# A change to a kernel

A Trainium2 kernel in raw Bass. Each change is traced through the code before it is run; then its result is given, and at the end why.

## The inputs

From the reference program:

~~~python
kernel_name = 'mk_conv_preact_d2_conv_nchw256_r4_c53013'
~~~

The reference program's inputs, by name, type and shape:

~~~text
x: float32 [4, 64, 24, 24]
L0_conv_w_off: float32 [18, 64, 3, 3]
L0_conv_b_off: float32 [18]
L0_conv_w_def: float32 [64, 64, 3, 3]
L0_conv_b_def: float32 [64]
L1_conv_w_off: float32 [27, 64, 3, 3]
L1_conv_b_off: float32 [27]
L1_conv_w: float32 [64, 64, 3, 3]
L1_conv_b: float32 [64]
L1_conv_gamma: float32 [64]
L1_conv_beta: float32 [64]
~~~

## The kernel

This version passes the check below. Parts that the changes do not touch are left out, as marked.

~~~python
from contextlib import ExitStack
import numpy as np
import concourse.bass as bass
from concourse import mybir
F32, F16, I32 = mybir.dt.float32, mybir.dt.float16, mybir.dt.int32
ALU = mybir.AluOpType
ACT = mybir.ActivationFunctionType
AX = mybir.AxisListType
B, C, H, W = 4, 64, 24, 24
HW = H * W
TAPS = 9
LAYERS = 2
PAIRS = B // 2
STAGES = LAYERS * PAIRS
HALF = HW // 2
PADW = W + 2
BANK = 512
GN_EPS = 1e-5
ROWS = 5
REACH = 2
SPAN = ROWS * W
BLOCKS = -(-H // ROWS)
BIG = 32.0
OFF = 27
NOFF = 2 * TAPS
OFF_LANES = 68
PX, BY, ONE, LO, PY = 27, 28, 31, 32, 59
MLO = 64
MASK_LANES = MLO + OFF
YLO = 64
YROWS = 2 * YLO
THIRD = 8
UNITS = STAGES * 3
UPX = THIRD * W
WINDOWS = THIRD + 2
SLOT = TAPS * W
CHUNKS = 4
AHEAD = 2
Y_AHEAD = 3
X_AHEAD = 4
XA_BUFS = 5
RING = 4
def first(t):
    return min(max(t - REACH, 0), H - ROWS)
def taps_of(w):
    rows = [ky for ky in range(3) if 0 <= w - ky < THIRD]
    return 3 * rows[0], 3 * rows[-1] + 3
CHUNK_WINDOWS = [(0, 8, 1, 9), (2, 3), (4, 5), (6, 7)]
CHUNK_AT = {0: 0, 1: 1, 2: 2, 3: 3}
W_AT = {5: (0, 1), 6: (2, 3), 7: (4, 5), 8: (6, 7, 8)}
def head():
    return [("stats", 0), ("aggr", 0), ("norm", 0), ("normed", 0), ("xt", (0, 0)), ("xt", (0, 1)), ("conv", (0, 0, 5)),
            ("stats", 1), ("aggr", 1), ("norm", 1), ("normed", 1), ("conv", (0, 5, 9)), ("offsets", 0),
            ("split", (0, 0, 4)), ("conv", (1, 0, 5)), ("y", (0, 0))]
def plan():
    at = {g: [] for g in range(-TAPS - X_AHEAD, UNITS * TAPS)}
    def put(g, name, arg):
        at[g].append((name, arg))
    def rows(m, j, g):
        put(g, "y", (m, j))
        rows_out(m, j, g + 1)
    def rows_out(m, j, g):
        if m >= PAIRS:
            put(g, "mask", (m, j))
        put(g, "y high", (m, j))
        put(g, "y low", (m, j))
    rows_out(0, 0, -13)
    put(-13, "conv", (1, 5, 9))
    put(-11, "largest", 0)
    put(-10, "flag", 0)
    put(-9, "xt", (1, 0))
    put(-8, "xt", (1, 1))
    put(-7, "offsets", 1)
    put(-4, "split", (1, 0, 1))
    put(-3, "split", (1, 1, 2))
    put(-2, "split", (1, 2, 3))
    put(-1, "split", (1, 3, 4))
    put(0, "largest", 1)
    put(1, "flag", 1)
    for j in range(3):
        for m in range(STAGES):
            if m or j:
                rows(m, j, 27 * (m - 1) + 13 + 9 * j)
    for m in range(PAIRS, STAGES):
        g = 27 * (m - 1)
        put(g, "aggr", m)
        put(g + 1, "norm", m)
        put(g + 2, "normed", m)
        put(g + 3, "xt", (m, 0))
        put(g + 4, "xt", (m, 1))
        for i, t0, t1 in ((3, 0, 1), (4, 1, 4), (5, 4, 5), (6, 5, 6), (7, 6, 7), (8, 7, 8), (9, 8, 9)):
            put(g + i, "conv", (m, t0, t1))
        put(g + 9, "offsets", m)
        put(g + 10, "split", (m, 0, 2))
        put(g + 11, "split", (m, 2, 4))
        put(g + 11, "sigmoid", m)
        put(g + 12, "mask split", (m, 0, 2))
        put(g + 13, "mask split", (m, 2, 4))
        put(g + 15, "largest", m)
        put(g + 16, "flag", m)
    g = 27 * (STAGES - 1)
    put(g, "final mean", 0)
    put(g + 1, "final var", 0)
    put(g + 2, "final out", 0)
    return at
PLAN = plan()
def sampled(g, ahead):
    n = g + TAPS + ahead
    return n if 0 <= n < UNITS * TAPS else None
def per_step(*samples):
    yield from head()
    for g, parts in PLAN.items():
        for name, ahead in samples:
            if (n := sampled(g, ahead)) is not None:
                yield name, n
        yield from parts
        if g % 27 == 26 and g > 0:
            yield "stage end", g // 27
def numbered(program, names):
    jobs, by = {}, []
    for name, arg in program:
        if name == "stage end":
            by.append(len(jobs))
        elif name in names:
            jobs[name, arg] = len(jobs)
    return jobs, by
BY_ACT, BY_DVE = ("x", "xt", "y"), ("s", "norm", "flag", "mask")
FILL, _ = numbered(per_step(("x", X_AHEAD), ("s", Y_AHEAD)), BY_ACT + BY_DVE)
ACT_TAKE, ACT_TAKES_BY = numbered(per_step(("x", X_AHEAD)), BY_ACT)
DVE_TAKE, DVE_TAKES_BY = numbered(per_step(("s", AHEAD)), BY_DVE)
IN_BANK = {r: job for job, r in FILL.items()}
JOB = {("conv", m): m for m in range(STAGES)}
JOB |= {(f"final {name}", p): STAGES + 2 * p + i for p in range(PAIRS) for i, name in enumerate(("mean", "var"))}
def constants():
    q_row, q_col = np.arange(SPAN) // W, np.arange(SPAN) % W
    ex = np.zeros((128, TAPS, 128), np.float16)
    ef = np.zeros((128, TAPS, 128), np.float16)
    em = np.zeros((128, TAPS, 128), np.float16)
    sel = np.zeros((128, TAPS, 128), np.float16)
    ey = np.zeros((128, 2, YLO), np.float16)
    my = np.zeros((128, 2, YLO), np.float16)
    for k in range(TAPS):
        rows = slice(ROWS * k, ROWS * (k + 1))
        ex[[2 * k + 1, LO + 2 * k + 1, PX], k, 0:SPAN] = 1
        ex[ONE, k, 0:SPAN] = k % 3 - 1 - q_col
        ef[[2 * k, LO + 2 * k, PY], k, 0:SPAN] = 1
        ef[ONE, k, 0:SPAN] = k // 3 - 1 - q_row
        em[[NOFF + k, MLO + NOFF + k], k, 0:SPAN] = 1
        ey[[2 * k, LO + 2 * k, BY + k // 3], :, rows] = 1
        ey[ONE, :, rows] = -np.arange(ROWS)
        my[[NOFF + k, MLO + NOFF + k], :, rows] = 1
        for part in range(2):
            for i in range(ROWS):
                sel[part * YLO + k * ROWS + i, k, 0:SPAN] = q_row == i
    soon = np.concatenate([a.reshape(128, -1) for a in (ey, my, ex, sel)], 1)
    late = np.concatenate([a.reshape(128, -1) for a in (ef, em)], 1)
    at = np.arange(128)
    same = at[:, None] // 2 == at[None, :] // 2
    ident = np.eye(128, dtype=np.float32)
    pair = np.where(same, 0.5, 0).astype(np.float32)
    diff = np.where(same, -0.5, 0).astype(np.float32) + ident
    block = np.where(at[:, None] // C == at[None, :] // C, 1 / C, 0).astype(np.float32)
    full = np.concatenate([ident, pair, diff, block], 1)
    low = (at >= YLO).astype(np.float32)
    cols = np.concatenate([low[:, None], np.tile(-ROWS * np.arange(BLOCKS, dtype=np.float32), (128, 1))], 1)
    p = np.arange(HW)
    r = p // W
    pos = np.stack([p % W] + [r + ky - 1 - np.clip(r + ky - 1 - REACH, 0, H - ROWS) for ky in range(3)] + [np.ones(HW), r])
    return soon, late, full, cols, np.repeat(pos.astype(np.float16)[:, None], 2, 1)
def build(nc, x, w_off, w_def, vecs, c_soon, c_late, c_full, c_pos, out):
    ctx = ExitStack()
    with ctx:
        def sb(name, shape, dt=F32):
            return ctx.enter_context(nc.sbuf_tensor(name, shape, dt))
        def sem(name):
            return ctx.enter_context(nc.semaphore(name))
        x_l = sb("x_l", [128, PAIRS, HW])
        x_mid = sb("x_mid", [128, PAIRS, HW])
        xn = [sb(f"xn{i}", [128, HW]) for i in range(2)]
        xpad = [sb(f"xpad{i}", [128, PADW * PADW]) for i in range(2)]
        xpad_v = [v[:, :].rearrange("p (h w) -> p h w", h=PADW) for v in xpad]
        w_o = [sb(f"w_o{l}", [128, TAPS, 64]) for l in range(LAYERS)]
        w_d = [sb(f"w_d{l}", [128, TAPS, 128]) for l in range(LAYERS)]
        vec = sb("vec", [128, 12])
        soon = sb("soon", [128, 2 * YROWS + 2 * TAPS * 128], F16)
        late = sb("late", [128, 2 * TAPS * 128], F16)
        full = sb("full", [128, 4 * 128])
        b_off = [vec[:, l:l + 1] for l in range(LAYERS)]
        b_def = [vec[:, 2 + l:3 + l] for l in range(LAYERS)]
        gamma, beta = vec[:, 4:5], vec[:, 5:6]
        low_y = vec[0:YROWS, 6:7]
        ident, pair_m, diff_m, block_m = (full[:, 128 * i:128 * (i + 1)] for i in range(4))
        def tables(v):
            return v.rearrange("p (k q) -> p k q", k=TAPS)
        ey, my = soon[:, 0:YROWS], soon[:, YROWS:2 * YROWS]
        ex = tables(soon[:, 2 * YROWS:2 * YROWS + TAPS * 128])
        sel = tables(soon[:, 2 * YROWS + TAPS * 128:])
        ef, em = tables(late[:, 0:TAPS * 128]), tables(late[:, TAPS * 128:])
        bn = sb("bn", [128, STAGES + PAIRS, 3, 6])
        chan = sb("chan", [128, STAGES, 2])
        group = sb("group", [128, STAGES, 3])
        gsq = sb("gsq", [128, STAGES])
        gvar = sb("gvar", [128, STAGES])
# ... lines 204 to 212 left out
        flag = sb("flag", [1, STAGES], I32)
        pos = [sb(f"pos{i}", [OFF_LANES, 2, HW], F16) for i in range(2)]
# ... lines 215 to 217 left out
        ya = sb("ya", [YROWS, 2 * UPX])
        yu = sb("yu", [YROWS, 2 * UPX])
        ym = sb("ym", [YROWS, 2 * UPX])
        yh = sb("yh", [YROWS, 2 * UPX], F16)
        ytent = [sb(f"ytent{i}", [YROWS, 2, UPX], F16) for i in range(2)]
        xa = sb("xa", [SPAN, XA_BUFS, 2 * UPX])
        s = [sb(f"s{i}", [SPAN, WINDOWS + THIRD, SLOT]) for i in range(2)]
        val = [sb(f"val{i}", [128, WINDOWS, SLOT]) for i in range(2)]
        zeros = sb("zeros", [1, HALF], F16)
        y = sb("y", [128, PAIRS, HW])
        fin = sb("fin", [128, PAIRS, 8])
        res = sb("res", [128, PAIRS, HW])
        g_ex, g_ef, g_em = (sb(n, [128, 128], F16) for n in ("g_ex", "g_ef", "g_em"))
# ... lines 231 to 233 left out
        ring = ctx.enter_context(nc.psum_tensor("ring", [128, RING, BANK], F32))
        ib, xb = ring[:, 0:2, :], ring[:, 2:4, :]
        vb = ctx.enter_context(nc.psum_tensor("vb", [128, 2, BANK], F32))
        ob = ctx.enter_context(nc.psum_tensor("ob", [128, 2, BANK], F32))
# ... lines 238 to 249 left out
        off_ready, omax_ready, flag_ready = sem("off_ready"), sem("omax_ready"), sem("flag_ready")
        pos_high, pos_low = sem("pos_high"), sem("pos_low")
        sig_ready, mask_high, mask_low = sem("sig_ready"), sem("mask_high"), sem("mask_low")
        yu_ready, yh_ready, ytent_ready = sem("yu_ready"), sem("yh_ready"), sem("ytent_ready")
        ring_full, act_took, dve_took = sem("ring_full"), sem("act_took"), sem("dve_took")
        xu_ready = sem("xu_ready")
        vb_full, val_ready = sem("vb_full"), sem("val_ready")
        sums_full, sums_taken = sem("sums_full"), sem("sums_taken")
        fin_stats, fin_var, fin_rstd, fin_ready = sem("fin_stats"), sem("fin_var"), sem("fin_rstd"), sem("fin_ready")
        relu_ready, res_ready, stored = sem("relu_ready"), sem("res_ready"), sem("stored")
        g_act, g_dve, g_pe, g_sum, g_out = ([sem(f"{n}{m}") for m in range(STAGES)]
                                            for n in ("g_act", "g_dve", "g_pe", "g_sum", "g_out"))
        block = ctx.enter_context(nc.Block())
        def where(m):
            return m // PAIRS, m % PAIRS
        def wait_full(eng, name, arg):
            if (name, arg) in FILL:
                eng.wait_ge(ring_full, FILL[name, arg] + 1)
            else:
                eng.wait_ge(t_full, JOB[name, arg] + 1)
        def wait_taken(eng, name, arg):
            if name in BY_ACT:
                eng.wait_ge(act_took, ACT_TAKE[name, arg] + 1)
            elif name in BY_DVE:
                eng.wait_ge(dve_took, DVE_TAKE[name, arg] + 1)
            else:
                eng.wait_ge(t_free, JOB[name, arg] + 1)
        def bank(name, arg):
            return ring[:, FILL[name, arg] % RING, :]
        def pos_wait(eng, m):
            eng.wait_ge(pos_high, 4 * (m + 1))
            eng.wait_ge(pos_low, 4 * (m + 1))
        def quarters(tile, m):
            for h in range(2):
                for i in range(2):
                    r = 64 * h + 32 * i
                    yield tile[r:r + OFF, :], i, slice(HALF * h, HALF * (h + 1))
        def shifted_wait(eng, m):
            eng.wait_ge(shifted_here[m % 2], 16 * 8 * (m // 2 + 1))
        def halves(v):
            return v.rearrange("p (h c) -> p h c", h=2)
        def g_steps(l):
            return 2 * (1 + BLOCKS + 1), 2 * (1 + l + 2 * BLOCKS), 2 * (1 + l + 2 * BLOCKS) + 1
        def conv_bank(m):
            return sums if m == 1 else tb
        def far(eng, m):
            eng.wait_ge(flag_ready, m + 1)
            return eng.value_load(flag[0:1, m:m + 1], min_val=0, max_val=1) != 0
        @block.sync
        def _(sp):
            def pair_of(a, p):
                return a[2 * p:2 * p + 2].rearrange("i c f -> (i c) f")
            sp.dma_start(x_l[:, 0, :], pair_of(x, 0)).then_inc(x_here[0], 16)
            sp.dma_start(w_o[0][:, :, :], w_off[0]).then_inc(wo_here[0], 16)
            sp.dma_start(x_l[:, 1, :], pair_of(x, 1)).then_inc(x_here[1], 16)
            sp.dma_start(soon[:, :], c_soon).then_inc(soon_here, 16)
            sp.wait_ge(cleared, 3)
            for i in range(2):
                sp.dma_start(pos[i][PX:ONE + 1, :, :], c_pos[0:5]).then_inc(pos_const, 16)
                sp.dma_start(pos[i][PY:PY + 1, :, :], c_pos[5:6]).then_inc(pos_const, 16)
            sp.wait_ge(cleared, 7)
            for l in range(LAYERS):
                for i in range(2):
                    sp.dma_start(w_d[l][64 * i:64 * i + 64, :, 64 * i:64 * i + 64], w_def[l]).then_inc(wd_here[l], 16)
                if l == 0:
                    sp.dma_start(w_o[1][:, :, :], w_off[1]).then_inc(wo_here[1], 16)
            sp.dma_start(late[:, :], c_late).then_inc(late_here, 16)
            def shifts(m):
                wait_taken(sp, "xt", (m, 1))
                for r in range(1, ROWS):
                    n = SPAN - W * r
                    a, b = blk[m % 2], shifted[m % 2]
                    sp.dma_start(b[0:n, :, r - 1, :], a[W * r:SPAN, 0:BLOCKS - 1, :]).then_inc(shifted_here[m % 2], 16)
                    sp.dma_start(b[n:SPAN, :, r - 1, :], a[0:W * r, 1:BLOCKS, :]).then_inc(shifted_here[m % 2], 16)
            for m in range(STAGES):
                shifts(m)
            for p in range(PAIRS):
                sp.wait_ge(res_ready, p + 1)
                sp.dma_start(pair_of(out, p), res[:, p, :]).then_inc(stored, 16)
            sp.wait_ge(stored, 16 * PAIRS)
        @block.gpsimd
        def _(pool):
            nc.gpsimd.memset(minus_half[:, :], -0.5).then_inc(cleared, 1)
            for i in range(2):
                nc.gpsimd.memset(pos[i][:, :, :].bitcast(F32), 0.0).then_inc(cleared, 1)
            for i in range(2):
                nc.gpsimd.memset(xpad[i][:, :], 0.0).then_inc(cleared, 1)
            for l in range(LAYERS):
                nc.gpsimd.memset(w_d[l][:, :, :], 0.0).then_inc(cleared, 1)
            for i in range(2):
                nc.gpsimd.memset(msk[i][:, :, :].bitcast(F32), 0.0).then_inc(cleared, 1)
            nc.gpsimd.memset(zeros[:, :], 0.0).then_inc(cleared, 1)
            def norm(m):
                pool.wait_ge(gvar_ready, m + 1)
                nc.gpsimd.tensor_tensor(rstd[:, m:m + 1], gvar[:, m:m + 1], minus_half[:, :], ALU.pow)\
                    .then_inc(rstd_ready, 1)
            def final_var(p):
                pool.wait_ge(fin_var, p + 1)
                nc.gpsimd.tensor_tensor(fin[:, p, 5:6], fin[:, p, 4:5], minus_half[:, :], ALU.pow).then_inc(fin_rstd, 1)
            def clamp(g):
                if (n := sampled(g, X_AHEAD)) is not None:
                    wait_taken(pool, "x", n)
                    v = xa[:, n % XA_BUFS, :]
                    nc.gpsimd.tensor_scalar(v, v, 1.0, 0.0, ALU.min, ALU.max).then_inc(xu_ready, 1)
            part = {"norm": norm, "final var": final_var}
            pool.wait_ge(cleared, 1)
            for name, a in head():
                if name in part:
                    part[name](a)
            for g, parts in PLAN.items():
                clamp(g)
# ... lines 361 to 365 left out
        def _(act):
            act.dma_start(full[:, :], c_full).then_inc(full_here, 16)
            act.dma_start(vec[:, :], vecs).then_inc(vec_here, 16)
            act.wait_ge(cleared, 1)
            nc.scalar.activation(warm[:, :], minus_half[:, :], ACT.Sigmoid).then_inc(warmed, 1)
            act.wait_ge(vec_here, 16)
            def transposed(a):
                m, i = a
                wait_full(act, "xt", a)
                v = bank("xt", a)
                if i:
                    nc.scalar.activation(blk[m % 2][0:HW - 4 * SPAN, 4, :], v[0:HW - 4 * SPAN, 0:128], ACT.Copy)\
                        .then_inc(act_took, 1)
                else:
                    nc.scalar.activation(blk[m % 2][:, 0:4, :], v[0:SPAN, :].rearrange("q (j c) -> q j c", j=4),
                                         ACT.Copy).then_inc(act_took, 1)
            def normed(m):
                act.wait_ge(xn_ready, m + 1)
                if m < 2:
                    act.wait_ge(cleared, 4 + m)
                else:
                    wait_full(act, "conv", m - 2)
                nc.scalar.activation(xpad_v[m % 2][:, 1:H + 1, 1:W + 1], xn[m % 2][:, :].rearrange("p (h w) -> p h w", h=H),
                                     ACT.Copy).then_inc(xpad_ready, 1)
            def offsets(m):
                l, p = where(m)
                wait_full(act, "conv", m)
                if m:
                    act.wait_ge(pos_low, 4 * m)
                    act.wait_ge(omax_ready, m)
                if m > PAIRS:
                    act.wait_ge(mask_low, 4 * (m - PAIRS))
                nc.scalar.activation(off[:, :], conv_bank(m)[:, 0:HALF], ACT.Identity, bias=b_off[l]).then_inc(t_free, 1)
            def split(a):
                m, q0, q1 = a
                act.wait_ge(cleared, 3)
                act.wait_ge(off_ready, 2 * m + 1)
                for v, i, c in list(quarters(off_h, m))[q0:q1]:
                    nc.scalar.activation(pos[m % 2][0:OFF, i, c], v, ACT.Copy).then_inc(pos_high, 1)
            def sigmoid(m):
                n = m - PAIRS
                wait_taken(act, "conv", m)
                if n:
                    act.wait_ge(mask_low, 4 * n)
                    act.wait_ge(mask_high, 4 * n)
                nc.scalar.activation(sig[:, :], off[:, :], ACT.Sigmoid).then_inc(sig_ready, 1)
                act.wait_ge(sig_ready, 2 * n + 1)
                nc.scalar.activation(sig_h[:, :], sig[:, :], ACT.Copy).then_inc(sig_ready, 1)
            def mask_split(a):
                m, q0, q1 = a
                act.wait_ge(cleared, 9)
                act.wait_ge(sig_ready, 2 * (m - PAIRS) + 2)
                for v, i, c in list(quarters(sig_h, m))[q0:q1]:
                    nc.scalar.activation(msk[m % 2][0:OFF, i, c], v, ACT.Copy).then_inc(mask_high, 1)
            def rows(a):
                m, j = a
                n = 3 * m + j
                wait_full(act, "y", a)
                if n:
                    act.wait_ge(yu_ready, n)
                nc.scalar.activation(ya[:, :], bank("y", a)[0:YROWS, 0:2 * UPX], ACT.Abs).then_inc(act_took, 1)
            def y_high(a):
                m, j = a
                n = 3 * m + j
                if n:
                    act.wait_ge(ytent_ready, n)
                if m < PAIRS:
                    act.wait_ge(yu_ready, n + 1)
                else:
                    wait_taken(act, "mask", a)
                nc.scalar.activation(yh[:, :], (yu if m < PAIRS else ym)[:, :], ACT.Identity, scale=low_y).then_inc(yh_ready, 1)
            def column_distances(g):
                if (n := sampled(g, X_AHEAD)) is not None:
                    wait_full(act, "x", n)
                    if n >= XA_BUFS:
                        wait_taken(act, "s", n - XA_BUFS)
                    nc.scalar.activation(xa[:, n % XA_BUFS, :], bank("x", n)[0:SPAN, 0:2 * UPX], ACT.Abs)\
                        .then_inc(act_took, 1)
            def values(g):
                u, k = divmod(g, TAPS)
                if g < 0 or k not in CHUNK_AT:
                    return
                c = CHUNK_AT[k]
                n = CHUNKS * u + c
                act.wait_ge(vb_full, n + 1)
                if u >= 2:
                    act.wait_ge(sums_full, u - 1)
                v = vb[:, n % 2, 0:2 * SLOT].rearrange("p (w c) -> p w c", w=2)
                d = val[u % 2]
                if c:
                    nc.scalar.activation(d[:, 2 * c:2 * c + 2, :], v, ACT.Copy).then_inc(val_ready, 1)
                else:
                    nc.scalar.activation(d[:, 0:2, 0:6 * W], v[:, :, 0:6 * W], ACT.Copy).then_inc(val_ready, 1)
                    nc.scalar.activation(d[:, THIRD:THIRD + 2, 3 * W:SLOT], v[:, :, 3 * W:SLOT], ACT.Copy)\
                        .then_inc(val_ready, 1)
            def sums_out(u):
                m, j = divmod(u, 3)
                l, p = where(m)
                if l:
                    act.wait_ge(sums_full, u + 1)
                    nc.scalar.activation(y[:, p, UPX * j:UPX * (j + 1)], sums[:, 0:UPX], ACT.Identity, bias=b_def[l])\
                        .then_inc(sums_taken, 1)
            def general(m):
# ... lines 469 to 471 left out
                with act.Fori(0, TAPS) as k:
# ... lines 473 to 477 left out
                    for i in range(2):
                        na1, np1 = na // 2, (np_ - 1) // 2
                        act.wait_ge(g_pe[m], np_ * k + np1 * i + 2)
                        nc.scalar.activation(halves(g_xt[:, :]), xb[0:SPAN, :, 0:HALF], ACT.Abs).then_inc(g_act[m], 1)
                        for j in range(BLOCKS):
                            act.wait_ge(g_pe[m], np_ * k + np1 * i + 3 + l + 2 * j)
                            if i or j:
                                act.wait_ge(g_dve[m], nd * k + (nd // 2) * i + 1 + l + 2 * j)
                            nc.scalar.activation(halves(g_yt[:, :]), ib[0:SPAN, :, 0:HALF], ACT.Abs,
                                                 bias=vec[0:SPAN, 7 + j:8 + j]).then_inc(g_act[m], 1)
                        act.wait_ge(g_pe[m], np_ * k + np1 * i + 2 + l + 2 * BLOCKS)
                        r = slice(64 * i, 64 * i + 64)
# ... lines 490 to 493 left out
                        .then_inc(g_out[m], 1)
                act.wait_ge(g_out[m], 1)
            def final_out(p):
                act.wait_ge(fin_ready, p + 1)
                nc.scalar.activation(res[:, p, :], y[:, p, :], ACT.Relu, scale=fin[:, p, 6:7], bias=fin[:, p, 7:8])\
                    .then_inc(relu_ready, 1)
            part = {"normed": normed, "xt": transposed, "offsets": offsets, "split": split, "sigmoid": sigmoid, "mask split": mask_split, "y": rows, "y high": y_high, "final out": final_out}
            for name, a in head():
                if name in part:
                    part[name](a)
            for g, parts in PLAN.items():
                column_distances(g)
                values(g)
# ... lines 507 to 516 left out
        def _(dve):
            count = [0]
            def then(ins):
                count[0] += 1
                ins.then_inc(dve_c, 1)
                dve.wait_ge(dve_c, count[0])
            def stats(m):
                dve.wait_ge(x_here[m], 16)
                for i in range(3):
                    nc.vector.bn_stats(bn[:, m, i, :], x_l[:, m, UPX * i:UPX * (i + 1)]).then_inc(dve_c, 1)
                    count[0] += 1
            def aggr(m):
                dve.wait_ge(dve_c, count[0])
                nc.vector.bn_aggr(chan[:, m, :], bn[:, m, :, :]).then_inc(stats_ready, 1)
            def norm(m):
                wait_full(dve, "norm", m)
                nc.vector.tensor_copy(group[:, m, :], bank("norm", m)[:, 0:3]).then_inc(dve_took, 1)
                wait_taken(dve, "norm", m)
                then(nc.vector.tensor_tensor(gsq[:, m:m + 1], group[:, m, 2:3], group[:, m, 2:3], ALU.mult))
                nc.vector.tensor_scalar(gvar[:, m:m + 1], group[:, m, 1:2], gsq[:, m:m + 1], GN_EPS, ALU.add, ALU.add)\
                    .then_inc(gvar_ready, 1)
            def source(m):
                return (x_mid if m >= PAIRS else x_l)[:, m % PAIRS, :]
            def normed(m):
                dve.wait_ge(rstd_ready, m + 1)
                if m >= 2:
                    dve.wait_ge(xpad_ready, m - 1)
                    wait_full(dve, "xt", (m - 2, 1))
                nc.vector.tensor_scalar(xn[m % 2][:, :], source(m), group[:, m, 0:1], rstd[:, m:m + 1], ALU.subtract, ALU.mult)\
                    .then_inc(xn_ready, 1)
            def split(a):
                m, q0, q1 = a
                if q0 == 0:
                    wait_taken(dve, "conv", m)
                    if m:
                        dve.wait_ge(pos_high, 4 * m)
                    nc.vector.tensor_scalar(off_h[:, :], off[:, :], -BIG, BIG, ALU.max, ALU.min).then_inc(off_ready, 1)
                    nc.vector.tensor_scalar(off_c[:, :], off[:, :], -BIG, BIG, ALU.max, ALU.min).then_inc(off_ready, 1)
                    dve.wait_ge(off_ready, 2 * m + 2)
                for (v, i, c), (high, _, _) in list(zip(quarters(off_c, m), quarters(off_h, m)))[q0:q1]:
                    nc.vector.tensor_tensor(pos[m % 2][LO:LO + OFF, i, c], v, high, ALU.subtract).then_inc(pos_low, 1)
            def mask_split(a):
                m, q0, q1 = a
                dve.wait_ge(cleared, 9)
                dve.wait_ge(sig_ready, 2 * (m - PAIRS) + 2)
                for (v, i, c), (high, _, _) in list(zip(quarters(sig, m), quarters(sig_h, m)))[q0:q1]:
                    nc.vector.tensor_tensor(msk[m % 2][MLO:MLO + OFF, i, c], v, high, ALU.subtract).then_inc(mask_low, 1)
            def largest(m):
                nc.vector.tensor_reduce(omax[:, m:m + 1], off[:, :], axis=AX.X, op=ALU.max, apply_absolute_value=True)\
                    .then_inc(omax_ready, 1)
            def find_far(m):
                wait_full(dve, "flag", m)
                v = bank("flag", m)[0:1, 0:128].rearrange("p (a k d) -> p a k d", a=4, k=16)[:, :, 0:TAPS, 0]
                nc.vector.tensor_reduce(oall[:, m:m + 1], v, axis=AX.XY, op=ALU.max).then_inc(dve_took, 1)
                wait_taken(dve, "flag", m)
                nc.vector.tensor_scalar(flag[:, m:m + 1], oall[:, m:m + 1], float(REACH), None, ALU.is_gt)\
                    .then_inc(flag_ready, 1)
            def rows(a):
                m, j = a
                n = 3 * m + j
                wait_taken(dve, "y", a)
                if n:
                    dve.wait_ge(ytent_ready, n)
                    dve.wait_ge(yh_ready, n)
                nc.vector.tensor_scalar(yu[:, :], ya[:, :], 1.0, 1.0, ALU.min, ALU.subtract).then_inc(yu_ready, 1)
            def masked(a):
                m, j = a
                wait_full(dve, "mask", a)
                dve.wait_ge(yu_ready, 3 * m + j + 1)
                nc.vector.tensor_tensor(ym[:, :], bank("mask", a)[0:YROWS, 0:2 * UPX], yu[:, :], ALU.mult)\
                    .then_inc(dve_took, 1)
            def y_low(a):
                m, j = a
                n = 3 * m + j
                dve.wait_ge(yh_ready, n + 1)
                if n >= 2:
                    wait_full(dve, "s", TAPS * (n - 1) - 1)
                d = ytent[n % 2][:, :, :].rearrange("p i c -> p (i c)")
                nc.vector.tensor_tensor(d, (yu if m < PAIRS else ym)[:, :], yh[:, :], ALU.subtract).then_inc(ytent_ready, 1)
            def sampling(g):
                if (n := sampled(g, AHEAD)) is not None:
                    u, k = divmod(n, TAPS)
                    if u >= 2 and k == 0:
                        dve.wait_ge(vb_full, CHUNKS * (u - 1))
                    dve.wait_ge(xu_ready, n + 1)
                    wait_full(dve, "s", n)
                    nc.vector.scalar_tensor_tensor(
                        out=s[u % 2][:, k // 3:k // 3 + 2 * THIRD, W * k:W * (k + 1)],
                        in0=xa[:, n % XA_BUFS, :].rearrange("q (r c) -> q r c", c=W), scalar=1.0,
                        in1=bank("s", n)[0:SPAN, 0:2 * UPX].rearrange("q (r c) -> q r c", c=W),
                        op0=ALU.subtract, op1=ALU.mult).then_inc(dve_took, 1)
            def residual(u):
                m, j = divmod(u, 3)
                l, p = where(m)
                if not l:
                    c = slice(UPX * j, UPX * (j + 1))
                    dve.wait_ge(vec_here, 16)
                    dve.wait_ge(sums_full, u + 1)
                    nc.vector.scalar_tensor_tensor(out=x_mid[:, p, c], in0=sums[:, 0:UPX], scalar=b_def[0],
                                                   in1=x_l[:, p, c], op0=ALU.add, op1=ALU.add).then_inc(sums_taken, 1)
            def summed_stats(u):
                m, j = divmod(u, 3)
                l, p = where(m)
                c = slice(UPX * j, UPX * (j + 1))
                dve.wait_ge(sums_taken, u + 1)
                v = (y if l else x_mid)[:, p, c]
                nc.vector.bn_stats(bn[:, PAIRS + m, j, :], v).then_inc(dve_c, 1)
                count[0] += 1
# ... lines 625 to 657 left out
            def final_mean(p):
                dve.wait_ge(dve_c, count[0])
                nc.vector.bn_aggr(fin[:, p, 0:2], bn[:, 2 * PAIRS + p, :, :]).then_inc(fin_stats, 1)
                wait_full(dve, "final mean", p)
                nc.vector.tensor_copy(fin[:, p, 2:4], tb[:, 0:2]).then_inc(t_free, 1)
                wait_taken(dve, "final mean", p)
                then(nc.vector.tensor_tensor(fin[:, p, 4:5], fin[:, p, 0:1], fin[:, p, 2:3], ALU.subtract))
                nc.vector.tensor_tensor(fin[:, p, 5:6], fin[:, p, 4:5], fin[:, p, 4:5], ALU.mult).then_inc(fin_stats, 1)
            def final_var(p):
                wait_full(dve, "final var", p)
                nc.vector.tensor_scalar(fin[:, p, 4:5], tb[:, 0:1], fin[:, p, 3:4], GN_EPS, ALU.add, ALU.add)\
                    .then_inc(t_free, 1)
                wait_taken(dve, "final var", p)
                dve.sem_inc(fin_var, 1)
                dve.wait_ge(fin_rstd, p + 1)
                then(nc.vector.tensor_scalar(fin[:, p, 6:7], fin[:, p, 5:6], gamma, None, ALU.mult))
                then(nc.vector.tensor_tensor(fin[:, p, 4:5], fin[:, p, 2:3], fin[:, p, 6:7], ALU.mult))
                nc.vector.tensor_scalar(fin[:, p, 7:8], fin[:, p, 4:5], -1.0, beta, ALU.mult, ALU.add).then_inc(fin_ready, 1)
            def final_out(p):
                dve.wait_ge(relu_ready, p + 1)
                nc.vector.tensor_tensor(res[:, p, :], res[:, p, :], x_mid[:, p, :], ALU.add).then_inc(res_ready, 1)
# ... lines 679 to 699 left out
        def _(pe):
            mm = nc.tensor.matmul
            def take(name, arg):
                if (name, arg) in FILL:
                    r = FILL[name, arg]
                    if r >= RING:
                        wait_taken(pe, *IN_BANK[r - RING])
                elif (name, arg) != ("conv", 1) and JOB[name, arg]:
                    pe.wait_ge(t_free, JOB[name, arg])
            def norm(m):
                pe.wait_ge(stats_ready, m + 1)
                take("norm", m)
                v = bank("norm", m)
                mm(v[:, 0:2], pair_m, chan[:, m, :], start=True, stop=True)
                mm(v[:, 2:3], diff_m, chan[:, m, 0:1], start=True, stop=True).then_inc(ring_full, 1)
            def transposes(a):
                m, i = a
                pe.wait_ge(xn_ready, m + 1)
                take("xt", a)
                v = bank("xt", a)
                for j in range(4, BLOCKS) if i else range(4):
                    n = min(ROWS, H - ROWS * j)
                    last = nc.tensor.transpose(v[0:W * n, 128 * (j % 4):128 * (j % 4) + 128],
                                               xn[m % 2][:, SPAN * j:SPAN * j + W * n], ident)
                last.then_inc(ring_full, 1)
# ... lines 725 to 738 left out
            def largest_offset(m):
                pe.wait_ge(omax_ready, m + 1)
                take("flag", m)
                nc.tensor.transpose(bank("flag", m)[0:1, 0:128], omax[:, m:m + 1], ident).then_inc(ring_full, 1)
            def rows(a):
                m, j = a
                l, p = where(m)
                pe.wait_ge(soon_here, 16)
                pe.wait_ge(pos_const, 64)
                pos_wait(pe, m)
                take("y", a)
                for d in range(2):
                    last = mm(bank("y", a)[64 * d:64 * d + 64, 0:2 * UPX], ey[0:OFF_LANES, 64 * d:64 * d + 64],
                              pos[m % 2][:, :, UPX * j:UPX * (j + 1)], start=True, stop=True)
                last.then_inc(ring_full, 1)
            def mask_rows(a):
                m, j = a
                pe.wait_ge(mask_high, 4 * (m - PAIRS + 1))
                pe.wait_ge(mask_low, 4 * (m - PAIRS + 1))
                take("mask", a)
                for d in range(2):
                    last = mm(bank("mask", a)[64 * d:64 * d + 64, 0:2 * UPX], my[0:MASK_LANES, 64 * d:64 * d + 64],
                              msk[m % 2][:, :, UPX * j:UPX * (j + 1)], start=True, stop=True)
                last.then_inc(ring_full, 1)
            def row_spread(n):
                u, k = divmod(n, TAPS)
                for d in range(2):
                    last = mm(bank("s", n)[64 * d:64 * d + 64, 0:2 * UPX], sel[:, k, 64 * d:64 * d + 64],
                              ytent[u % 2][:, :, :], start=True, stop=True)
                return last
            def spread(g):
                if (n := sampled(g, X_AHEAD)) is not None:
                    u, k = divmod(n, TAPS)
                    m, j = divmod(u, 3)
                    pos_wait(pe, m)
                    take("x", n)
                    for d in range(2):
                        last = mm(bank("x", n)[64 * d:64 * d + 64, 0:2 * UPX], ex[0:OFF_LANES, k, 64 * d:64 * d + 64],
                                  pos[m % 2][:, :, UPX * j:UPX * (j + 1)], start=True, stop=True)
                    last.then_inc(ring_full, 1)
                if (n := sampled(g, Y_AHEAD)) is not None:
                    pe.wait_ge(ytent_ready, n // TAPS + 1)
                    take("s", n)
                    row_spread(n).then_inc(ring_full, 1)
            def products(g):
                u, k = divmod(g, TAPS)
# ... lines 785 to 824 left out
            def clear_sums():
                for h in range(2):
                    mm(ob[:, h, 0:HALF], zeros[0:1, 0:128], zeros[0:1, 0:HALF], start=True, stop=False,
                       skip_group_check=True)
            def general(m):
# ... lines 830 to 839 left out
                with pe.Fori(0, TAPS) as k:
                    pe.wait_ge(g_sum[m], 4 * k + 4)
                    for i in range(2):
# ... lines 843 to 854 left out
                        for j in range(BLOCKS):
# ... lines 856 to 863 left out
                            for h in range(2):
                                last = mm(vb[64 * i:64 * i + 64, h, 0:HALF], blk[m % 2][0:q, j, 64 * i:64 * i + 64],
                                          g_s[0:q, HALF * h:HALF * (h + 1)], start=j == 0, stop=j == BLOCKS - 1,
                                          skip_group_check=True)
                            last.then_inc(g_pe[m], 1)
                        pe.wait_ge(g_act[m], na * k + na1 * (i + 1))
                    for h in range(2):
                        last = mm(ob[:, h, 0:HALF], g_w[:, :], g_v[:, HALF * h:HALF * (h + 1)], start=False, stop=False,
                                  skip_group_check=True)
                    last.then_inc(g_pe[m], 1)
                pe.wait_ge(g_out[m], 1)
                n = sampled(27 * m + 26, Y_AHEAD)
# ... lines 876 to 879 left out
            def final_mean(p):
                pe.wait_ge(fin_stats, 2 * p + 1)
                take("final mean", p)
                mm(tb[:, 0:2], block_m, fin[:, p, 0:2], start=True, stop=True).then_inc(t_full, 1)
            def final_var(p):
                pe.wait_ge(fin_stats, 2 * p + 2)
                take("final var", p)
                mm(tb[:, 0:1], block_m, fin[:, p, 5:6], start=True, stop=True).then_inc(t_full, 1)
            part = {"norm": norm, "xt": transposes, "conv": conv, "flag": largest_offset, "y": rows, "mask": mask_rows,
                    "final mean": final_mean, "final var": final_var}
            pe.wait_ge(full_here, 16)
            for name, a in head():
                if name in part:
                    part[name](a)
            for g, parts in PLAN.items():
# ... lines 895 to 905 left out
def kernel(x, L0_conv_w_off, L0_conv_b_off, L0_conv_w_def, L0_conv_b_def,
# ... lines 907 to 909 left out
    def off_rows(a):
        a = np.asarray(a)
        return np.tile(np.pad(a, (0, 32 - a.shape[0])), 4)
    def off_taps(w):
        w = np.asarray(w)
        t = np.zeros((2, C, TAPS, 2, 32), np.float32)
        for i in range(2):
            t[i, :, :, i, 0:w.shape[0]] = w.transpose(1, 2, 3, 0).reshape(C, TAPS, w.shape[0])
        return t.reshape(2 * C, TAPS, 64)
    def def_taps(w):
        return np.asarray(w).transpose(1, 2, 3, 0).reshape(C, TAPS, C)
    def twice(a):
        a = np.asarray(a)
        return np.concatenate([a, a], 0)
    soon, late, full, cols, pos = constants()
    vecs = np.stack([off_rows(L0_conv_b_off), off_rows(L1_conv_b_off), twice(L0_conv_b_def), twice(L1_conv_b),
                     twice(L1_conv_gamma), twice(L1_conv_beta)], 1)
    arrays = {
        "x": np.ascontiguousarray(np.asarray(x).reshape(B, C, HW)),
        "w_off": np.ascontiguousarray(np.stack([off_taps(L0_conv_w_off), off_taps(L1_conv_w_off)])),
        "w_def": np.ascontiguousarray(np.stack([def_taps(L0_conv_w_def), def_taps(L1_conv_w)])),
        "vecs": np.ascontiguousarray(np.concatenate([vecs, cols], 1)), "c_soon": soon, "c_late": late, "c_full": full,
        "c_pos": np.ascontiguousarray(pos),
    }
    nc = bacc.Bacc("TRN2", target_bir_lowering=False, num_devices=1)
    args = {n: nc.dram_tensor(n, a.shape, mybir.dt.from_np(a.dtype), kind="ExternalInput").ap() for n, a in arrays.items()}
    out = nc.dram_tensor("out", (B, C, HW), F32, kind="ExternalOutput").ap()
    build(nc, out=out, **args)
    r = run_bass_kernel_spmd(nc, [arrays], core_ids=[0])
    return r.results[0]["out"].reshape(B, C, H, W)
~~~

## The check

Each version is built for the chip and then run in the instruction-level simulator with its race detector on. The run must end, and the outputs must be finite and agree with the reference within bounds. A version can fail by a data race, a semaphore race, a deadlock, NaN or inf, wrong values, a read of memory that it has not written, or a refusal by the build. The simulator fills memory that was never written with NaN and refuses most reads of bytes that still belong to an earlier tile.

## Change 1, to the kernel above

~~~diff
--- before.py
+++ after.py
@@ -40,6 +40,7 @@
 X_AHEAD = 4
 XA_BUFS = 5
 RING = 4
+CT_TAPS = (0, 5, TAPS)
 def first(t):
     return min(max(t - REACH, 0), H - ROWS)
 def taps_of(w):
@@ -64,6 +65,11 @@
             put(g, "mask", (m, j))
         put(g, "y high", (m, j))
         put(g, "y low", (m, j))
+    for m in range(STAGES):
+        for j, g in ((1, 14), (2, 20)):
+            for b in range(2):
+                put(27 * (m - 1) + g, "c", (3 * m + j, b))
+            put(27 * (m - 1) + g, "columns", 3 * m + j)
     rows_out(0, 0, -13)
     put(-13, "conv", (1, 5, 9))
     put(-11, "largest", 0)
@@ -104,6 +110,8 @@
     put(g + 2, "final out", 0)
     return at
 PLAN = plan()
+def by_dma(u):
+    return 2 * (u // 3) + u % 3 - 1 if u % 3 else None
 def sampled(g, ahead):
     n = g + TAPS + ahead
     return n if 0 <= n < UNITS * TAPS else None
@@ -111,7 +119,7 @@
     yield from head()
     for g, parts in PLAN.items():
         for name, ahead in samples:
-            if (n := sampled(g, ahead)) is not None:
+            if (n := sampled(g, ahead)) is not None and (name != "x" or by_dma(n // TAPS) is None):
                 yield name, n
         yield from parts
         if g % 27 == 26 and g > 0:
@@ -124,10 +132,11 @@
         elif name in names:
             jobs[name, arg] = len(jobs)
     return jobs, by
-BY_ACT, BY_DVE = ("x", "xt", "y"), ("s", "norm", "flag", "mask")
+BY_ACT, BY_DVE = ("x", "c", "xt", "y"), ("s", "norm", "flag", "mask")
 FILL, _ = numbered(per_step(("x", X_AHEAD), ("s", Y_AHEAD)), BY_ACT + BY_DVE)
 ACT_TAKE, ACT_TAKES_BY = numbered(per_step(("x", X_AHEAD)), BY_ACT)
 DVE_TAKE, DVE_TAKES_BY = numbered(per_step(("s", AHEAD)), BY_DVE)
+CLAMP, _ = numbered(per_step(("x", X_AHEAD)), ("x", "c"))
 IN_BANK = {r: job for job, r in FILL.items()}
 JOB = {("conv", m): m for m in range(STAGES)}
 JOB |= {(f"final {name}", p): STAGES + 2 * p + i for p in range(PAIRS) for i, name in enumerate(("mean", "var"))}
@@ -137,6 +146,7 @@
     ef = np.zeros((128, TAPS, 128), np.float16)
     em = np.zeros((128, TAPS, 128), np.float16)
     sel = np.zeros((128, TAPS, 128), np.float16)
+    ec = np.zeros((128, 2, 128), np.float16)
     ey = np.zeros((128, 2, YLO), np.float16)
     my = np.zeros((128, 2, YLO), np.float16)
     for k in range(TAPS):
@@ -149,10 +159,14 @@
         ey[[2 * k, LO + 2 * k, BY + k // 3], :, rows] = 1
         ey[ONE, :, rows] = -np.arange(ROWS)
         my[[NOFF + k, MLO + NOFF + k], :, rows] = 1
+        b = int(k >= CT_TAPS[1])
+        own = slice(W * (k - CT_TAPS[b]), W * (k - CT_TAPS[b] + 1))
+        ec[[2 * k + 1, LO + 2 * k + 1, PX], b, own] = 1
+        ec[ONE, b, own] = k % 3 - 1 - np.arange(W)
         for part in range(2):
             for i in range(ROWS):
                 sel[part * YLO + k * ROWS + i, k, 0:SPAN] = q_row == i
-    soon = np.concatenate([a.reshape(128, -1) for a in (ey, my, ex, sel)], 1)
+    soon = np.concatenate([a.reshape(128, -1) for a in (ey, my, ec, ex, sel)], 1)
     late = np.concatenate([a.reshape(128, -1) for a in (ef, em)], 1)
     at = np.arange(128)
     same = at[:, None] // 2 == at[None, :] // 2
@@ -167,7 +181,7 @@
     r = p // W
     pos = np.stack([p % W] + [r + ky - 1 - np.clip(r + ky - 1 - REACH, 0, H - ROWS) for ky in range(3)] + [np.ones(HW), r])
     return soon, late, full, cols, np.repeat(pos.astype(np.float16)[:, None], 2, 1)
-def build(nc, x, w_off, w_def, vecs, c_soon, c_late, c_full, c_pos, out):
+def build(nc, x, w_off, w_def, vecs, c_soon, c_late, c_full, c_pos, tents, out):
     ctx = ExitStack()
     with ctx:
         def sb(name, shape, dt=F32):
@@ -182,7 +196,7 @@
         w_o = [sb(f"w_o{l}", [128, TAPS, 64]) for l in range(LAYERS)]
         w_d = [sb(f"w_d{l}", [128, TAPS, 128]) for l in range(LAYERS)]
         vec = sb("vec", [128, 12])
-        soon = sb("soon", [128, 2 * YROWS + 2 * TAPS * 128], F16)
+        soon = sb("soon", [128, 2 * YROWS + 2 * 128 + 2 * TAPS * 128], F16)
         late = sb("late", [128, 2 * TAPS * 128], F16)
         full = sb("full", [128, 4 * 128])
         b_off = [vec[:, l:l + 1] for l in range(LAYERS)]
@@ -193,8 +207,9 @@
         def tables(v):
             return v.rearrange("p (k q) -> p k q", k=TAPS)
         ey, my = soon[:, 0:YROWS], soon[:, YROWS:2 * YROWS]
-        ex = tables(soon[:, 2 * YROWS:2 * YROWS + TAPS * 128])
-        sel = tables(soon[:, 2 * YROWS + TAPS * 128:])
+        ec = soon[:, 2 * YROWS:2 * YROWS + 2 * 128].rearrange("p (b q) -> p b q", b=2)
+        ex = tables(soon[:, 2 * YROWS + 2 * 128:2 * YROWS + 2 * 128 + TAPS * 128])
+        sel = tables(soon[:, 2 * YROWS + 2 * 128 + TAPS * 128:])
         ef, em = tables(late[:, 0:TAPS * 128]), tables(late[:, TAPS * 128:])
         bn = sb("bn", [128, STAGES + PAIRS, 3, 6])
         chan = sb("chan", [128, STAGES, 2])
@@ -221,6 +236,8 @@
         yh = sb("yh", [YROWS, 2 * UPX], F16)
         ytent = [sb(f"ytent{i}", [YROWS, 2, UPX], F16) for i in range(2)]
         xa = sb("xa", [SPAN, XA_BUFS, 2 * UPX])
+        ct = sb("ct", [SPAN, 2, 2 * UPX])
+        xt = sb("xt", [SPAN, 2, TAPS, 2 * UPX])
         s = [sb(f"s{i}", [SPAN, WINDOWS + THIRD, SLOT]) for i in range(2)]
         val = [sb(f"val{i}", [128, WINDOWS, SLOT]) for i in range(2)]
         zeros = sb("zeros", [1, HALF], F16)
@@ -253,6 +270,7 @@
         yu_ready, yh_ready, ytent_ready = sem("yu_ready"), sem("yh_ready"), sem("ytent_ready")
         ring_full, act_took, dve_took = sem("ring_full"), sem("act_took"), sem("dve_took")
         xu_ready = sem("xu_ready")
+        ct_out, xt_here = sem("ct_out"), [sem(f"xt_here{i}") for i in range(2)]
         vb_full, val_ready = sem("vb_full"), sem("val_ready")
         sums_full, sums_taken = sem("sums_full"), sem("sums_taken")
         fin_stats, fin_var, fin_rstd, fin_ready = sem("fin_stats"), sem("fin_var"), sem("fin_rstd"), sem("fin_ready")
@@ -321,8 +339,23 @@
                     a, b = blk[m % 2], shifted[m % 2]
                     sp.dma_start(b[0:n, :, r - 1, :], a[W * r:SPAN, 0:BLOCKS - 1, :]).then_inc(shifted_here[m % 2], 16)
                     sp.dma_start(b[n:SPAN, :, r - 1, :], a[0:W * r, 1:BLOCKS, :]).then_inc(shifted_here[m % 2], 16)
-            for m in range(STAGES):
-                shifts(m)
+            def columns(u):
+                i = by_dma(u)
+                for b in range(2):
+                    lanes = W * (CT_TAPS[b + 1] - CT_TAPS[b])
+                    sp.wait_ge(xu_ready, CLAMP["c", (u, b)] + 1)
+                    sp.dma_start(tents[i, W * CT_TAPS[b]:W * CT_TAPS[b + 1], :], ct[0:lanes, b, :]).then_inc(ct_out, 16)
+                if i >= 2:
+                    wait_taken(sp, "s", TAPS * (3 * ((i - 2) // 2) + i % 2 + 2) - 1)
+                sp.wait_ge(ct_out, 32 * (i + 1))
+                for r in range(ROWS):
+                    sp.dma_start(xt[W * r:W * (r + 1), i % 2, :, :], tents[i].rearrange("(k q) f -> q k f", k=TAPS))\
+                        .then_inc(xt_here[i % 2], 16)
+            for name, a in per_step():
+                if name == "xt" and a[1]:
+                    shifts(a[0])
+                elif name == "columns":
+                    columns(a)
             for p in range(PAIRS):
                 sp.wait_ge(res_ready, p + 1)
                 sp.dma_start(pair_of(out, p), res[:, p, :]).then_inc(stored, 16)
@@ -347,11 +380,16 @@
                 pool.wait_ge(fin_var, p + 1)
                 nc.gpsimd.tensor_tensor(fin[:, p, 5:6], fin[:, p, 4:5], minus_half[:, :], ALU.pow).then_inc(fin_rstd, 1)
             def clamp(g):
-                if (n := sampled(g, X_AHEAD)) is not None:
+                if ("x", n := sampled(g, X_AHEAD)) in FILL:
                     wait_taken(pool, "x", n)
-                    v = xa[:, n % XA_BUFS, :]
+                    v = xa[:, n % TAPS % XA_BUFS, :]
                     nc.gpsimd.tensor_scalar(v, v, 1.0, 0.0, ALU.min, ALU.max).then_inc(xu_ready, 1)
-            part = {"norm": norm, "final var": final_var}
+            def clamp_columns(a):
+                u, b = a
+                wait_taken(pool, "c", a)
+                v = ct[0:W * (CT_TAPS[b + 1] - CT_TAPS[b]), b, :]
+                nc.gpsimd.tensor_scalar(v, v, 1.0, 0.0, ALU.min, ALU.max).then_inc(xu_ready, 1)
+            part = {"norm": norm, "c": clamp_columns, "final var": final_var}
             pool.wait_ge(cleared, 1)
             for name, a in head():
                 if name in part:
@@ -435,12 +473,21 @@
                     wait_taken(act, "mask", a)
                 nc.scalar.activation(yh[:, :], (yu if m < PAIRS else ym)[:, :], ACT.Identity, scale=low_y).then_inc(yh_ready, 1)
             def column_distances(g):
-                if (n := sampled(g, X_AHEAD)) is not None:
+                if ("x", n := sampled(g, X_AHEAD)) in FILL:
                     wait_full(act, "x", n)
-                    if n >= XA_BUFS:
+                    if n % TAPS >= XA_BUFS:
                         wait_taken(act, "s", n - XA_BUFS)
-                    nc.scalar.activation(xa[:, n % XA_BUFS, :], bank("x", n)[0:SPAN, 0:2 * UPX], ACT.Abs)\
+                    elif n >= TAPS:
+                        wait_taken(act, "s", TAPS * (n // TAPS - 2) - 1)
+                    nc.scalar.activation(xa[:, n % TAPS % XA_BUFS, :], bank("x", n)[0:SPAN, 0:2 * UPX], ACT.Abs)\
                         .then_inc(act_took, 1)
+            def column_rows(a):
+                u, b = a
+                wait_full(act, "c", a)
+                if i := by_dma(u):
+                    act.wait_ge(ct_out, 32 * i)
+                lanes = W * (CT_TAPS[b + 1] - CT_TAPS[b])
+                nc.scalar.activation(ct[0:lanes, b, :], bank("c", a)[0:lanes, 0:2 * UPX], ACT.Abs).then_inc(act_took, 1)
             def values(g):
                 u, k = divmod(g, TAPS)
                 if g < 0 or k not in CHUNK_AT:
@@ -497,7 +544,7 @@
                 act.wait_ge(fin_ready, p + 1)
                 nc.scalar.activation(res[:, p, :], y[:, p, :], ACT.Relu, scale=fin[:, p, 6:7], bias=fin[:, p, 7:8])\
                     .then_inc(relu_ready, 1)
-            part = {"normed": normed, "xt": transposed, "offsets": offsets, "split": split, "sigmoid": sigmoid, "mask split": mask_split, "y": rows, "y high": y_high, "final out": final_out}
+            part = {"normed": normed, "xt": transposed, "c": column_rows, "offsets": offsets, "split": split, "sigmoid": sigmoid, "mask split": mask_split, "y": rows, "y high": y_high, "final out": final_out}
             for name, a in head():
                 if name in part:
                     part[name](a)
@@ -598,11 +645,17 @@
                     u, k = divmod(n, TAPS)
                     if u >= 2 and k == 0:
                         dve.wait_ge(vb_full, CHUNKS * (u - 1))
-                    dve.wait_ge(xu_ready, n + 1)
+                    i = by_dma(u)
+                    if i is None:
+                        dve.wait_ge(xu_ready, CLAMP["x", n] + 1)
+                        tent = xa[:, k % XA_BUFS, :]
+                    else:
+                        dve.wait_ge(xt_here[i % 2], 16 * ROWS * (i // 2 + 1))
+                        tent = xt[:, i % 2, k, :]
                     wait_full(dve, "s", n)
                     nc.vector.scalar_tensor_tensor(
                         out=s[u % 2][:, k // 3:k // 3 + 2 * THIRD, W * k:W * (k + 1)],
-                        in0=xa[:, n % XA_BUFS, :].rearrange("q (r c) -> q r c", c=W), scalar=1.0,
+                        in0=tent.rearrange("q (r c) -> q r c", c=W), scalar=1.0,
                         in1=bank("s", n)[0:SPAN, 0:2 * UPX].rearrange("q (r c) -> q r c", c=W),
                         op0=ALU.subtract, op1=ALU.mult).then_inc(dve_took, 1)
             def residual(u):
@@ -766,8 +819,17 @@
                     last = mm(bank("s", n)[64 * d:64 * d + 64, 0:2 * UPX], sel[:, k, 64 * d:64 * d + 64],
                               ytent[u % 2][:, :, :], start=True, stop=True)
                 return last
+            def column_spread(a):
+                u, b = a
+                m, j = divmod(u, 3)
+                pos_wait(pe, m)
+                take("c", a)
+                for d in range(2):
+                    last = mm(bank("c", a)[64 * d:64 * d + 64, 0:2 * UPX], ec[0:OFF_LANES, b, 64 * d:64 * d + 64],
+                              pos[m % 2][:, :, UPX * j:UPX * (j + 1)], start=True, stop=True)
+                last.then_inc(ring_full, 1)
             def spread(g):
-                if (n := sampled(g, X_AHEAD)) is not None:
+                if ("x", n := sampled(g, X_AHEAD)) in FILL:
                     u, k = divmod(n, TAPS)
                     m, j = divmod(u, 3)
                     pos_wait(pe, m)
@@ -885,7 +947,7 @@
                 pe.wait_ge(fin_stats, 2 * p + 2)
                 take("final var", p)
                 mm(tb[:, 0:1], block_m, fin[:, p, 5:6], start=True, stop=True).then_inc(t_full, 1)
-            part = {"norm": norm, "xt": transposes, "conv": conv, "flag": largest_offset, "y": rows, "mask": mask_rows,
+            part = {"norm": norm, "xt": transposes, "c": column_spread, "conv": conv, "flag": largest_offset, "y": rows, "mask": mask_rows,
                     "final mean": final_mean, "final var": final_var}
             pe.wait_ge(full_here, 16)
             for name, a in head():
@@ -934,6 +996,7 @@
     nc = bacc.Bacc("TRN2", target_bir_lowering=False, num_devices=1)
     args = {n: nc.dram_tensor(n, a.shape, mybir.dt.from_np(a.dtype), kind="ExternalInput").ap() for n, a in arrays.items()}
     out = nc.dram_tensor("out", (B, C, HW), F32, kind="ExternalOutput").ap()
-    build(nc, out=out, **args)
+    tents = nc.dram_tensor("tents", (2 * STAGES, TAPS * W, 2 * UPX), F32).ap()
+    build(nc, tents=tents, out=out, **args)
     r = run_bass_kernel_spmd(nc, [arrays], core_ids=[0])
     return r.results[0]["out"].reshape(B, C, H, W)
~~~

### Trace

1. The hunks in order.
- CT_TAPS = (0, 5, 9).
- `plan` puts two "c" jobs and one "columns" at 27(m-1)+14 (unit 3m+1) and +20 (unit 3m+2), before `rows_out`.
- `by_dma(u)` numbers units with u%3 != 0 as 0..7, and `per_step` drops "x" for them.
- BY_ACT gains "c", and CLAMP numbers the Pool clamps.
- `ec` is built and placed in `soon` between `my` and `ex`; the views shift by 256 columns.
- New buffers are `ct` and `xt`, new semaphores `ct_out` and `xt_here[2]`, and a DRAM scratch `tents`.
- SP gains `columns`, interleaved with `shifts`. Pool gains `clamp_columns` and ACT `column_rows`. The xa slot becomes n%9%5. DVE chooses `xa` or `xt`. PE gains `column_spread`.

2. Do names and shapes build? `("x", n := sampled(...))` is a legal tuple, and `("x", None)` is not in FILL. The keys -13 and -7 (m=0) up to 74 exist in `at`. `soon` holds 256+256+256+... columns: ey and my take 2·128, then ec 256, ex 1152, sel 1152, total 2816. The tensor is 2·128 + 256 + 2304 = 2816, so the views match.

3. Space. Growth is ct 2·384·4 = 3072 B, xt 2·9·384·4 = 27648 B, soon 512 B: 31232 B. The printed large buffers (s 31104, val 17280, w_d 9216, xa 7680, x_l, x_mid, xn, w_o, y, res at 4608 each, and so on) plus blk and shifted inferred from their slices come to roughly 155 KB. The general-path buffers are partly left out. With about 10 KB for them the result is near 198 KB, against about 208 KiB usable in the Trainium skill's SBUF page. An exact total cannot be formed, but the margin is well above 5 KiB.

4. Are the values right? For k=6, b=1 and `own` = 24..47. ec has ones at the two column-offset rows and PX, and ONE carries k%3-1-w. That is ex's row for the same w, once instead of five times. ACT takes Abs, Pool clamps to [0,1], and DMA writes lanes 0:120 to tents rows 0:120 and lanes 0:96 to rows 120:216. The read view "(k q) f -> q k f" is [24, 9, 384], matching `xt[24r:24r+24, i%2, :, :]`; r = 0..4 fills all 120 partitions. Partition is dim 0, so each descriptor addresses its own lane. DVE then reads `xt[:, i%2, k, :]`, the same quantity as before.

5. PE operands for "c": at g=-13, are pos[0] and soon complete? The head has y(0,0), where PE waits `soon_here` 16 and `pos_const` 64; `pos_wait(pe, m)` then needs 4 and 4, supplied by split (0,0,4) in the head. For m=1 the splits end at -1, c is at 14; for m=2 they end at 38, c is at 41. Overwriting of pos[0] starts at g=37, after conv(2) is taken; TensorE matmuls complete in program order, so the c reads at -13 and -7 are finished.

6. Is `ct` reused safely? For i=1 ACT waits `ct_out` >= 32, which only both DMAs of i=0 together can supply, because DMA (1,0) waits for Pool's clamp of ACT's later write. For i=2 it waits 64. Before DMA (i,0) is issued, SP has passed 32·i in the previous `columns`. Pool writes in place after `wait_taken(pool, "c", a)`, and SP waits for CLAMP+1. Pool clamps x first in each g, then parts, as CLAMP counts; the tail of that loop is left out. The DMA page's warning about shared semaphores is met at the reload, since SP's wait there asks for every increment issued so far: 32(i+1).

7. `xt` slots: i=2 overwrites slot 0. SP waits for s sample 9·(0+0+2)-1 = 17, the last of unit 1, which is i=0. i=3 gives 26, unit 2. i=7 gives i'=5: 9·(3·2+1+2)-1 = 80, the last of unit 8, correct. DVE waits 80·(i//2+1), five DMAs of 16 each. Later increments on that semaphore come only after DVE's take, so no partial mix can satisfy it. `tents[i]` is separate for each i, so only write-then-read matters, and `ct_out` orders it.

8. xa slots: unit 0 uses 0,1,2,3,4,0,1,2,3. x(5) waits s(0), x(8) waits s(3). x(27), u=3, slot 0: waits s at 9·(3-2)-1 = 8, the end of unit 0. x(54) waits s(35), the end of unit 3. x(32), k=5, waits s(27). DVE reads k%5, the same slot. The dropped per-n reuse waits are thus replaced.

9. Can the ring of four banks block? At -13: head fills 0..4, x0=5, c=6, c=7; the take of each r-4 lies in the head. s(0) comes at -12, after ACT's y high. At -7 the order is x5,s4,xt(1,1) | x6,s5,c,c. c0 needs s4, taken by DVE at g=-7 sampling; c1 needs xt(1,1), taken at -8. At 14: s25,y | x27,s26,c,c. c0 needs s25, taken at DVE g=14 before its parts. At 41 a mask follows, making s,c,c,mask; the next x at 42 reuses the s bank, and DVE takes that s at the start of 42 needing nothing of PE's 42. At 20: c1 needs s31, taken by DVE at 20. No cycle appears.

10. SP order: does a reload block `shifts`? The order is shifts(0), columns 1, shifts(1), columns 2, columns 4 (waits s17, taken at g=6), columns 5 (s26, g=15), shifts(2) at 31, columns 7 at 41 (s44, taken at 33). PE needs shifts(2) only from g=54. ACT's `ct_out` 128 at 41 needs columns 5, which precedes shifts(2). Every wait points to an earlier g.

11. Stage end with `general`: x and c are taken in the g that fills them; the pending ring entry remains the one s. ACT_TAKES_BY is recounted from the same program. The bodies of `general` and the PE main loop are partly left out; nothing printed contradicts this.

12. Instruction legality: Pool touches only `ct` and `xa` in SBUF; ACT reads PSUM from partition 0; the matmul output is 384 fp32 (1536 B), one bank. The new DMAs are plain F32 copies on SP.

13. No fault was found. The riskiest access is the reload of `xt[i%2]`, closed by `wait_taken(sp, "s", ...)` on one side and `16 * ROWS * (i // 2 + 1)` on the other. The forecast is a pass; what remains open is the left-out loops and the estimated space.

Verdict before the run: it passes the check (chance of passing: 85 in 100).

### Result

The version passed the check. It also gave the right result on a Trainium2 chip.

## Why change 1 passed

A near version failed with a semaphore race:

~~~text
SemaphoreRace: DVE (I-1465) waits for semaphore $139 xt_here >= 80, which can be met by SP (I-82) (incremented it to 16), SP (I-83) (incremented it to 32), SP (I-84) (incremented it to 48), SP (I-85) (incremented it to 64), SP (I-86) (incremented it to 80) and also by SP (I-86) (incremented it to 80), SP (I-101) (incremented it to 96), SP (I-102) (incremented it to 112), SP (I-103) (incremented it to 128), SP (I-104) (incremented it to 144): on hardware the wait may pass after either.
~~~

From that version to this one:

~~~diff
--- before.py
+++ after.py
@@ -271,5 +271,5 @@
         ring_full, act_took, dve_took = sem("ring_full"), sem("act_took"), sem("dve_took")
         xu_ready = sem("xu_ready")
-        ct_out, xt_here = sem("ct_out"), sem("xt_here")
+        ct_out, xt_here = sem("ct_out"), [sem(f"xt_here{i}") for i in range(2)]
         vb_full, val_ready = sem("vb_full"), sem("val_ready")
         sums_full, sums_taken = sem("sums_full"), sem("sums_taken")
@@ -351,5 +351,5 @@
                 for r in range(ROWS):
                     sp.dma_start(xt[W * r:W * (r + 1), i % 2, :, :], tents[i].rearrange("(k q) f -> q k f", k=TAPS))\
-                        .then_inc(xt_here, 16)
+                        .then_inc(xt_here[i % 2], 16)
             for name, a in per_step():
                 if name == "xt" and a[1]:
@@ -479,5 +479,5 @@
                         wait_taken(act, "s", n - XA_BUFS)
                     elif n >= TAPS:
-                        wait_taken(act, "s", n - 2 * TAPS - 1)
+                        wait_taken(act, "s", TAPS * (n // TAPS - 2) - 1)
                     nc.scalar.activation(xa[:, n % TAPS % XA_BUFS, :], bank("x", n)[0:SPAN, 0:2 * UPX], ACT.Abs)\
                         .then_inc(act_took, 1)
@@ -651,5 +651,5 @@
                         tent = xa[:, k % XA_BUFS, :]
                     else:
-                        dve.wait_ge(xt_here, 16 * ROWS * (i + 1))
+                        dve.wait_ge(xt_here[i % 2], 16 * ROWS * (i // 2 + 1))
                         tent = xt[:, i % 2, k, :]
                     wait_full(dve, "s", n)
~~~

The easiest place to break was DVE's wait for the reloaded columns. Each reload is five SP DMAs, and nothing orders reload i=1 after reload i=0: `if i >= 2` exempts it from the slot wait, and `ct_out` covers only the stores to `tents`.

The near version counted all reloads on one `xt_here`. The message shows `xt_here >= 80` reachable by I-82 to I-86, likely reload i=0, and also with I-101 to I-104, likely four DMAs of i=1. By the Trainium skill's DMA page, two DMAs in flight on one semaphore can fill each other's count, so DVE could read `xt` slot 0 before all of it landed (not run on a chip).

This version increments `xt_here[i % 2]` and waits for `16 * ROWS * (i // 2 + 1)`. The next reload on the same semaphore, i+2, is issued only after `wait_taken(sp, "s", TAPS * (3 * ((i - 2) // 2) + i % 2 + 2) - 1)`, the last sample of the unit that used that slot. That sample follows DVE's wait, so no later increment can help meet it. The rule comes from the message and that page.

The trace in hindsight. The forecast was right. Step 7 decided it: it found that later increments on each parity semaphore come only after DVE's take, which is what the near version lacked.

Step 9 is right but short at 41: "making s,c,c,mask" names only the last four fills. There n = 41+9+4 = 54, unit 6, so x(54) is filled too and the order is x54, s53, c, c, mask. The mask reuses the bank of x54, a wait that the step does not check; ACT takes x54 at the start of 41. x55 at 42 reuses the bank of s53, as the step says, so no cycle arises.

Step 10 closes too widely with "Every wait points to an earlier g": `columns` waits for Pool's clamps of its own g, and `shifts` for ACT's take of its own g. Neither of those needs SP's work of that g, so no deadlock follows. In step 2 the opening "256+256+256+..." has one 256 too many; the total of 2816 is right.

Step 3 rested on an estimate and step 11 on left-out loops. The result settles the first: the build found space. For the second, the run ended with right values, on the chip as well, but nothing printed shows whether its inputs enter `general`.

To carry over. When DMA reloads of a double buffer signal a compute engine, check whether a later reload can be in flight before the wait for the earlier one passes. If it can, each slot needs its own semaphore, or the later reload must be ordered after the earlier one's increments, or the wait must ask for the total of both reloads; in every case the slot's next reload must be ordered after the reader.
